# A change to a kernel

A Trainium2 kernel in Tile for eight cores. Each change is traced through the code before it is run; then its result is given, and at the end why.

## The inputs

From the reference program:

~~~python
kernel_name = 'mk_flamingo_gated_d1_seqx_r8_07eef5'
~~~

The reference program's inputs, by name, type and shape, before any split over the cores:

~~~text
x: bfloat16 [4, 256, 256]
ctx_512: bfloat16 [4, 1601, 64]
g_xattn: bfloat16 [1]
g_ffn: bfloat16 [1]
L0_xattn_Wq: bfloat16 [2048, 256]
L0_xattn_w_kc_q: bfloat16 [16, 128, 192]
L0_xattn_w_kc_kv: bfloat16 [16, 128, 64]
L0_xattn_W_qr: bfloat16 [16, 192, 64]
L0_xattn_W_kr: bfloat16 [16, 64, 64]
L0_xattn_Wo: bfloat16 [256, 2048]
L0_ffn_w1: bfloat16 [1024, 256]
L0_ffn_g1: bfloat16 [256]
L0_ffn_w2: bfloat16 [1024, 256]
L0_ffn_g2: bfloat16 [256]
L0_ffn_w3: bfloat16 [256, 1024]
L0_ffn_g3: bfloat16 [1024]
~~~

## The kernel

This version passes the check below.

~~~python
import math
import ml_dtypes
import numpy as np
import concourse.bass as bass
import concourse.tile as tile
from concourse import mybir
from concourse.masks import make_identity
F = mybir.dt.float32
B = mybir.dt.bfloat16
H16 = mybir.dt.float16
ACT = mybir.ActivationFunctionType
OP = mybir.AluOpType
X = mybir.AxisListType.X
ALL = ("core_a", "core_b", "hbm")
MAGIC = 1536.0
NT = 13
R = 124
L = 1601
C0 = 4
C1 = 9
def input_shard_spec():
    return {
        "x": (("core_a", "core_b"), "hbm", None),
        "ctx_512": (("core_a", "core_b"), None, None),
        "L0_xattn_Wq": (ALL, None),
        "L0_xattn_w_kc_q": (ALL, None, None),
        "L0_xattn_w_kc_kv": (ALL, None, None),
        "L0_xattn_W_qr": (ALL, None, None),
        "L0_xattn_W_kr": (ALL, None, None),
        "L0_xattn_Wo": (None, ALL),
        "L0_ffn_w1": (ALL, None),
        "L0_ffn_w2": (ALL, None),
        "L0_ffn_w3": (None, ALL),
    }
def _rows():
    p, t = np.meshgrid(np.arange(R), np.arange(NT), indexing="ij")
    return np.where(p < R - 1, NT * p + t, L - NT + t)
def _rope_table():
    inv = (1.0 / 10000.0 ** (np.arange(0, 64, 2, dtype=np.float32) / 64)).astype(np.float32)
    f = np.arange(L, dtype=np.float32)[:, None] * inv[None, :]
    sin = np.repeat(np.sin(f), 2, axis=-1)
    cos = np.repeat(np.cos(f), 2, axis=-1)
    sin[:, :32] = -sin[:, :32]
    tab = np.stack([cos, sin], axis=1)[_rows()]
    return np.ascontiguousarray(tab).astype(ml_dtypes.bfloat16)
def kernel(tc, ins, outs):
    nc = tc.nc
    groups = [list(range(8))]
    x_in = ins["x"][0, :, :]
    ctx_in = ins["ctx_512"][0, :, :]
    rope_d = nc.inline_tensor(_rope_table(), name="rope_c")
    with tc.sbuf_pool(name="sb", bufs=1) as sb, tc.sbuf_pool(name="pp", bufs=3) as ppool, tc.psum_pool(
        name="ps", bufs=1
    ) as ps:
        def s_tile(dtype=F):
            return ps.tile([128, 1024] if dtype == F else [128, 2048], dtype, tag="s", bufs=2, name="s")
        def b_tile(tag, dtype=F):
            return ps.tile([128, 512] if dtype == F else [128, 1024], dtype, tag=tag, name=tag)
        def flat(ap):
            names = "abcd"[: len(ap.shape) - 1]
            return ap.rearrange("p %s -> p (%s)" % (" ".join(names), " ".join(names)))
        order = tc.manual_schedule(
            engines={
                mybir.EngineType.PE,
                mybir.EngineType.DVE,
                mybir.EngineType.Activation,
                mybir.EngineType.Pool,
                mybir.EngineType.SP,
            }
        )
        order.__enter__()
        dz = sb.tile([128, 512], B, name="dz")
        nc.vector.memset(dz[:], 0.0)
        warm_t = [None]
        def warm_bank(tag):
            warm_t[0] = s_tile() if tag == "s" else b_tile(tag)
        def warm(n, cols, rhs=None):
            for _ in range(n):
                nc.tensor.matmul(
                    warm_t[0][:, 0:cols], dz[:, 0:128], dz[:, 0:cols] if rhs is None else rhs,
                    start=True, stop=True, skip_group_check=True,
                )
        warm_bank("avC")
        warm(5, 512)
        wq = sb.tile([128, 2, 256], B, name="wq")
        kcq = sb.tile([128, 2, 192], B, name="kcq")
        wqr = sb.tile([96, 2, 2, 64], B, name="wqr")
        wkr = sb.tile([128, 64], B, name="wkr")
        xt = sb.tile([128, 256], B, name="xt")
        kv = sb.tile([R, NT, 64], B, name="kv")
        rope = sb.tile([R, NT, 2, 64], B, name="rope")
        gx = sb.tile([128, 2], B, name="gx")
        g12 = sb.tile([128, 2, 256], B, name="g12")
        g3 = sb.tile([128, 1024], B, name="g3")
        kckv = sb.tile([128, 2, 64], B, name="kckv")
        wo = sb.tile([128, 2, 256], B, name="wo")
        wf = sb.tile([128, 3, 256], B, name="wf")
        ident = sb.tile([128, 128], B, name="ident")
        nc.sync.dma_start(out=wq[:], in_=ins["L0_xattn_Wq"][:, :].rearrange("(p s) d -> p s d", s=2))
        nc.scalar.dma_start(
            out=kcq[:],
            in_=ins["L0_xattn_w_kc_q"][:, :, :].rearrange("h k q -> (h k) q").rearrange("(p s) q -> p s q", s=2),
        )
        nc.gpsimd.dma_start(
            out=kv[R - 1 : R, :, :], in_=ctx_in[L - NT : L, :].rearrange("(p t) d -> p t d", p=1)
        )
        nc.sync.dma_start(out=xt[:], in_=x_in)
        nc.scalar.dma_start(out=wqr[:], in_=ins["L0_xattn_W_qr"][:, :, :].rearrange("h (p c) r -> p h c r", c=2))
        nc.gpsimd.dma_start(out=wkr[:], in_=ins["L0_xattn_W_kr"][:, :, :].rearrange("h d r -> (h d) r"))
        kv_src = ctx_in[0 : NT * (R - 1), :].rearrange("(p t) d -> p t d", t=NT)
        nc.sync.dma_start(out=kv[0 : R - 1, 0:C0, :], in_=kv_src[:, 0:C0, :])
        nc.scalar.preload_act_table_set("natural_log_exp_and_others")
        nc.sync.dma_start(out=rope[:, 0:C0], in_=rope_d[:, 0:C0, :, :])
        nc.sync.dma_start(out=kv[0 : R - 1, C0:NT, :], in_=kv_src[:, C0:NT, :])
        nc.sync.dma_start(out=rope[:, C0:NT], in_=rope_d[:, C0:NT, :, :])
        nc.sync.dma_start(out=wo[:], in_=ins["L0_xattn_Wo"][:, :].rearrange("(c p) k -> p c k", c=2))
        nc.sync.dma_start(out=kckv[:], in_=ins["L0_xattn_w_kc_kv"][:, :, :].rearrange("h k d -> k h d"))
        nc.sync.dma_start(out=wf[:, 0, :], in_=ins["L0_ffn_w1"][:, :])
        nc.sync.dma_start(out=wf[:, 1, :], in_=ins["L0_ffn_w2"][:, :])
        nc.sync.dma_start(
            out=wf[:, 2, :].rearrange("p (c k) -> p c k", c=2),
            in_=ins["L0_ffn_w3"][:, :].rearrange("(c p) k -> p c k", c=2),
        )
        nc.sync.dma_start(out=gx[:, 0:1], in_=ins["g_xattn"][:].partition_broadcast(128))
        nc.sync.dma_start(out=gx[:, 1:2], in_=ins["g_ffn"][:].partition_broadcast(128))
        for j, nm in enumerate(("L0_ffn_g1", "L0_ffn_g2")):
            nc.sync.dma_start(out=g12[:, j, :], in_=ins[nm][:].partition_broadcast(128))
        nc.sync.dma_start(out=g3[:], in_=ins["L0_ffn_g3"][:].partition_broadcast(128))
        make_identity(nc, ident[:])
        cst = sb.tile([128, 4], F, name="cst")
        for i, v in enumerate((1e-5, 1e-13, 0.5, -0.5)):
            nc.gpsimd.memset(cst[:, i : i + 1], v)
        magic = sb.tile([128, 1], F, name="magic")
        nc.gpsimd.memset(magic[:], MAGIC)
        lnk = sb.tile([128, 1], F, name="lnk")
        nc.gpsimd.memset(lnk[:], math.log(1.27e6))
        nmagic = sb.tile([128, 1], F, name="nmagic")
        nc.gpsimd.memset(nmagic[:], -MAGIC)
        kva = sb.tile([R, NT, 66], B, name="kva")
        nc.gpsimd.memset(kva[:, :, 64:66], 1.0)
        ones = sb.tile([128, 128], F, name="ones")
        nc.gpsimd.memset(ones[:], 1.0 / 262144.0)
        identh = sb.tile([128, 128], H16, name="identh")
        aown = sb.tile([128, 2, 128], B, name="aown")
        aev = sb.tile([128, 8, 2, 128], B, name="aev")
        bown = sb.tile([128, 1024], B, name="bown")
        bev = sb.tile([128, 8, 1024], B, name="bev")
        wabs = sb.tile([128, 3], F, name="wabs")
        sev = sb.tile([128, 8, 3], F, name="sev")
        wsend = sb.tile([128, 768], B, name="wsend")
        wev = sb.tile([128, 8, 768], B, name="wev")
        pid_v = nc.vector.partition_id()
        pid_g = nc.gpsimd.partition_id()
        coll = tc.collective(replica_groups=groups, shared_outs=[aev[:], sev[:], bev[:], wev[:]], sems=4)
        cc = coll.__enter__()
        sa, ss, sbb, sw = cc.sems
        st1 = sb.tile([128, 6], F, name="st1")
        mv1 = sb.tile([128, 2], F, name="mv1")
        rs1 = sb.tile([128, 2], F, name="rs1")
        xn = sb.tile([128, 256], B, name="xn")
        xnT = sb.tile([128, 2, 128], B, name="xnT")
        t1 = sb.tile([R, NT, 64], B, name="t1")
        t2 = sb.tile([R, NT, 64], B, name="t2")
        kvT = sb.tile([128, NT, 128], B, name="kvT")
        qT = sb.tile([128, 8, 128], B, name="qT")
        c1 = sb.tile([96, 2, 2, 256], B, name="c1")
        wT = sb.tile([128, 320], B, name="wT")
        m1 = sb.tile([96, 2, 128], B, name="m1")
        def rope_sin(t0, t1_):
            ts = slice(t0, t1_)
            nc.gpsimd.tensor_tensor(t2[:, ts, 0:32], kv[:, ts, 32:64], rope[:, ts, 1, 0:32], op=OP.mult)
            nc.gpsimd.tensor_tensor(t2[:, ts, 32:64], kv[:, ts, 0:32], rope[:, ts, 1, 32:64], op=OP.mult)
        def rope_cos(t0, t1_):
            ts = slice(t0, t1_)
            nc.vector.tensor_tensor(t1[:, ts, :], kv[:, ts, :], rope[:, ts, 0, :], op=OP.mult)
        def rope_add(t0, t1_):
            ts = slice(t0, t1_)
            nc.vector.tensor_tensor(kva[:, ts, 0:64], t1[:, ts, :], t2[:, ts, :], op=OP.add)
        def kvt_mm(t0, t1_, tag):
            kp = b_tile(tag, B)
            for t in range(t0, t1_):
                for j in range(2):
                    nc.tensor.transpose(
                        kp[64 * j : 64 * (j + 1), 128 * (t - t0) : 128 * (t - t0) + R], kva[:, t, 0:64], ident[0:R, 0:R]
                    )
            return kp[:, 0 : 128 * (t1_ - t0)].rearrange("p (t c) -> p t c", c=128)[:, :, 0:R]
        c1p = [b_tile("avA"), b_tile("avB")]
        for c in range(2):
            for s in range(2):
                for h in range(2):
                    nc.tensor.matmul(
                        c1p[h][0:96, 256 * c : 256 * (c + 1)],
                        kcq[64 * h : 64 * (h + 1), s, c::2],
                        wq[64 * h : 64 * (h + 1), s, :],
                        start=(s == 0),
                        stop=(s == 1),
                    )
        nc.vector.bn_stats(st1[:], xt[:])
        nc.vector.bn_aggr(mv1[:], st1[:])
        nc.scalar.activation(rs1[:, 0:1], mv1[:, 1:2], ACT.Ln, bias=cst[:, 0:1])
        nc.vector.tensor_copy(flat(c1[:, 1]), c1p[1][0:96, :])
        nc.scalar.copy(flat(c1[:, 0]), c1p[0][0:96, :])
        nc.scalar.activation(rs1[:, 1:2], rs1[:, 0:1], ACT.Exp, scale=-0.5)
        rope_sin(0, C0)
        wtp0 = b_tile("m", B)
        for h in range(2):
            nc.tensor.transpose(
                wtp0[:, 128 + 96 * h : 128 + 96 * (h + 1)],
                wqr[:, h, :, :].rearrange("p c r -> p (c r)"),
                ident[0:96, 0:96],
            )
        nc.tensor.transpose(wtp0[0:64, 0:128], wkr[:], ident[:])
        nc.tensor.transpose(wtp0[64:128, 0:128], wkr[:], ident[:])
        nc.vector.tensor_copy(wT[:], wtp0[:, 0:320])
        rope_cos(0, C0)
        warm(2, 256)
        m1p, m1q = s_tile(), s_tile()
        for h in range(2):
            for c, mp in ((0, m1p), (1, m1q)):
                nc.tensor.matmul(
                    mp[0:96, 64 * h : 64 * (h + 1)],
                    wT[64 * c : 64 * (c + 1), 128 + 96 * h : 128 + 96 * (h + 1)],
                    wT[64 * c : 64 * (c + 1), 64 * h : 64 * (h + 1)],
                    start=True,
                    stop=True,
                )
        nc.scalar.copy(m1[:, 1, :], m1q[0:96, 0:128])
        nc.vector.tensor_copy(m1[:, 0, :], m1p[0:96, 0:128])
        nc.vector.tensor_scalar(xn[:], xt[:], mv1[:, 0:1], rs1[:, 1:2], op0=OP.subtract, op1=OP.mult)
        rope_add(0, C0)
        warm(1, 256)
        ap_ = b_tile("avA")
        for h in range(2):
            for dc in range(2):
                for c in range(2):
                    nc.tensor.matmul(
                        ap_[:, 128 * dc + 64 * h : 128 * dc + 64 * (h + 1)],
                        c1[:, h, c, 128 * dc : 128 * (dc + 1)],
                        m1[:, c, 64 * h : 64 * (h + 1)],
                        start=(c == 0),
                        stop=(c == 1),
                    )
        xtp = b_tile("m", B)
        for c in range(2):
            nc.tensor.transpose(xtp[:, 128 * c : 128 * (c + 1)], xn[:, 128 * c : 128 * (c + 1)], ident[:])
        nc.scalar.copy(flat(xnT[:]), xtp[:, 0:256])
        nc.vector.tensor_copy(flat(aown[:]), ap_[:, 0:256])
        rope_cos(C0, C1)
        rope_sin(C0, C1)
        gt = sb.tile([128, 2], F, name="gt")
        gate = sb.tile([128, 2], F, name="gate")
        cc.remote_dma_broadcast_einops(
            aev[:].rearrange("p r c d -> p r (c d)"), flat(aown[:]), remote_sem=sa, repeat="R p f -> S p R f"
        )
        rope_sin(C1, NT)
        warm(2, 256)
        nc.scalar.copy(kvT[:, 0:C0, 0:R], kvt_mm(0, C0, "avB"))
        nc.gpsimd.tensor_scalar(gt[:], gx[:], 40.0, None, op0=OP.min)
        nc.scalar.activation(gt[:], gt[:], ACT.Exp, scale=2.0)
        nc.gpsimd.tensor_scalar(gt[:], gt[:], 1.0, None, op0=OP.add)
        warm(2, 256)
        qop = b_tile("m")
        for c in range(2):
            nc.tensor.matmul(qop[:, 0:128], aown[:, c, :], xnT[:, c, :], start=(c == 0), stop=(c == 1))
        rope_add(C0, C1)
        nc.vector.tensor_copy(qT[:, 0, :], qop[:, 0:128])
        warm(2, 512)
        kvt1 = kvt_mm(C0, C1, "avC")
        rope_cos(C1, NT)
        nc.gpsimd.tensor_copy(identh[:], ident[:])
        items = [(0, t) for t in range(NT)]
        items += [(j, t) for t in range(NT) for j in (1, 2)]
        items += [(j, t) for t in range(NT) for j in (3, 4)]
        items += [(j, t) for t in range(NT) for j in (5, 6)] + [(7, t) for t in range(NT)]
        units = [items[4 * u : 4 * u + 4] for u in range(len(items) // 4)]
        s_of, p_of = {}, {}
        ctxn = sb.tile([128, 16, 64], B, name="ctxn")
        rden = sb.tile([128, 16], F, name="rden")
        ctxT = sb.tile([128, 8, 128], B, name="ctxT")
        first_of_bank = set()
        banks = {}
        def scores(u):
            st = s_of[u] = s_tile()
            it = units[u]
            i = 0
            while i < 4:
                n = 1
                while i + n < 4 and it[i + n] == (it[i][0] + n, it[i][1]):
                    n += 1
                j, t = it[i]
                for par in range(2):
                    nc.tensor.matmul(
                        st[0:R, 512 * par + 128 * i : 512 * par + 128 * (i + n)],
                        kvT[64 * par : 64 * (par + 1), t, 0:R],
                        qT[64 * par : 64 * (par + 1), j : j + n, :],
                        start=True,
                        stop=True,
                    )
                i += n
        def exps(u):
            p = p_of[u] = ppool.tile([R, 2, 4, 128], B, name="p")
            nc.scalar.activation(flat(p[:]), s_of.pop(u)[0:R, :], ACT.Exp)
        def where(j):
            if j < 3:
                return "avA", 2 * j
            if j < 5:
                return "avB", 2 * (j - 3)
            return "avA2", 2 * (j - 5)
        def av(u):
            p = p_of.pop(u)
            for i, (j, t) in enumerate(units[u]):
                rows = R if t >= NT - 2 else R - 1
                key, o = where(j)
                fresh = key not in banks
                if fresh:
                    banks[key] = b_tile(key[0:3])
                for par in range(2):
                    nc.tensor.matmul(
                        banks[key][:, 65 * (o + par) : 65 * (o + par + 1)],
                        p[0:rows, par, i, :],
                        kva[0:rows, t, 0:65],
                        start=fresh and par == 0,
                        stop=t == NT - 1,
                        skip_group_check=True,
                    )
        def normalise(j0, n):
            key, o = where(j0)
            a3 = banks[key][:, 65 * o : 65 * (o + 2 * n)].rearrange("p (j d) -> p j d", d=65)
            hs = slice(2 * j0, 2 * (j0 + n))
            nc.vector.reciprocal(rden[:, hs].unsqueeze(2), a3[:, :, 64:65])
            nc.vector.tensor_tensor(
                ctxn[:, hs, :], a3[:, :, 0:64], rden[:, hs].unsqueeze(2).to_broadcast([128, 2 * n, 64]), op=OP.mult
            )
        def ctx_t(j0, n):
            cp = b_tile("m", B)
            for i in range(n):
                j = j0 + i
                nc.tensor.transpose(cp[:, 128 * i : 128 * (i + 1)], flat(ctxn[:, 2 * j : 2 * j + 2, :]), ident[:])
            nc.vector.tensor_copy(flat(ctxT[:, j0 : j0 + n, :]), cp[:, 0 : 128 * n])
        def b_of(j):
            return bown[:, :] if j == 0 else bev[:, j - 1, :]
        scores(0)
        exps(0)
        nc.vector.tensor_copy(kvT[:, C0:C1, 0:R], kvt1)
        rope_add(C1, NT)
        scores(1)
        kvt2 = kvt_mm(C1, NT, "avB")
        cc.wait_inc(sa, 16, acquire=[aev[:]])
        nc.vector.tensor_copy(aev[:, bass.ds(pid_v, 1), :, :], aev[:, 7:8, :, :])
        nc.vector.tensor_copy(kvT[:, C1:NT, 0:R], kvt2)
        def q_of(tag, j0, n):
            qp = b_tile(tag)
            for i in range(n):
                for c in range(2):
                    nc.tensor.matmul(
                        qp[:, 128 * i : 128 * (i + 1)], aev[:, j0 - 1 + i, c, :], xnT[:, c, :], start=(c == 0), stop=(c == 1)
                    )
            nc.vector.tensor_copy(flat(qT[:, j0 : j0 + n, :]), qp[:, 0 : 128 * n])
        q_of("m", 1, 2)
        ath = sb.tile([128, 3], F, name="ath")
        woT = sb.tile([128, 2, 256], B, name="woT")
        b32 = sb.tile([128, 256], F, name="b32")
        bs = sb.tile([128, 1], F, name="bs")
        def out_weights_a():
            wop = b_tile("m", B)
            for h in range(2):
                for c in range(2):
                    nc.tensor.transpose(
                        wop[:, (2 * h + c) * 128 : (2 * h + c + 1) * 128], wo[:, c, 128 * h : 128 * (h + 1)], ident[:]
                    )
            nc.vector.tensor_copy(flat(woT[:]), wop[:, 0:512])
        def gates():
            nc.vector.reciprocal(gt[:], gt[:])
            nc.gpsimd.tensor_scalar(gate[:], gt[:], -2.0, 1.0, op0=OP.mult, op1=OP.add)
        def out_weights_b():
            bp = b_tile("m")
            for h in range(2):
                nc.tensor.matmul(bp[64 * h : 64 * (h + 1), 0:256], kckv[:, h, :], woT[:, h, :], start=True, stop=True)
            nc.vector.tensor_scalar(
                b32[:], bp[:, 0:256], gate[:, 0:1], None, op0=OP.mult, op1=OP.add, accum_out=bs[:]
            )
            nc.gpsimd.tensor_copy(bown[:, 768:1024], b32[:])
            nc.vector.tensor_scalar(bs[:], bs[:], 1.0 / 256.0, None, op0=OP.mult)
            for j in range(2):
                nc.vector.scalar_tensor_tensor(
                    bown[:, 256 * j : 256 * (j + 1)], b32[:], bs[:], g12[:, j, :], op0=OP.subtract, op1=OP.mult
                )
            nc.vector.tensor_scalar(bown[:, 512:768], b32[:], bs[:], None, op0=OP.subtract)
            cc.remote_dma_broadcast_einops(bev[:], bown[:], remote_sem=sbb, repeat="R p f -> S p R f")
        smean = sb.tile([128, 3], F, name="smean")
        def weight_means():
            for j in range(3):
                nc.vector.tensor_reduce(
                    wabs[:, j : j + 1], wf[:, j, :], axis=X, op=OP.add, apply_absolute_value=True
                )
            cc.remote_dma_broadcast_einops(sev[:], wabs[:], remote_sem=ss, repeat="R p f -> S p R f")
        def ternary():
            cc.wait_inc(ss, 16, acquire=[sev[:]])
            ssum = sb.tile([128, 3], F, name="ssum")
            nc.vector.tensor_reduce(ssum[:], sev[:].rearrange("p r j -> p j r"), axis=X, op=OP.add)
            sp = b_tile("m")
            nc.tensor.matmul(sp[:, 0:3], ones[:], ssum[:], start=True, stop=True)
            nc.vector.tensor_copy(smean[:], sp[:, 0:3])
        th = sb.tile([128, 2, 3], F, name="th")
        lt = sb.tile([128, 3, 256], B, name="lt")
        tern = sb.tile([128, 3, 256], B, name="tern")
        def ternary_b():
            k_th = math.atanh(0.5)
            nc.vector.tensor_scalar(th[:, 1, :], smean[:], 1e-8, -k_th, op0=OP.add, op1=OP.mult)
            nc.vector.tensor_scalar(th[:, 0, :], smean[:], 1e-8, k_th, op0=OP.add, op1=OP.mult)
            for j in range(3):
                nc.vector.tensor_scalar(lt[:, j, :], wf[:, j, :], th[:, 1, j : j + 1], None, op0=OP.is_lt)
                nc.vector.scalar_tensor_tensor(
                    tern[:, j, :], wf[:, j, :], th[:, 0, j : j + 1], lt[:, j, :], op0=OP.is_gt, op1=OP.subtract
                )
        def ternary_c():
            wtp = b_tile("m", B)
            for j in range(3):
                for c in range(2):
                    nc.tensor.transpose(
                        wtp[:, (2 * j + c) * 128 : (2 * j + c + 1) * 128], tern[:, j, 128 * c : 128 * (c + 1)], ident[:]
                    )
            nc.vector.tensor_copy(wsend[:], wtp[:, 0:768])
            cc.remote_dma_broadcast_einops(wev[:], wsend[:], remote_sem=sw, repeat="R p f -> S p R f")
        def dequant():
            an = sb.tile([128, 3], F, name="an")
            ad = sb.tile([128, 3], F, name="ad")
            nc.gpsimd.tensor_scalar(ad[:], smean[:], -1.0, 1.0, op0=OP.mult, op1=OP.add)
            nc.vector.reciprocal(ad[:], ad[:])
            nc.gpsimd.tensor_scalar(an[:], smean[:], 1.0, None, op0=OP.add)
            nc.gpsimd.tensor_tensor(an[:], an[:], ad[:], op=OP.mult)
            nc.scalar.activation(ath[:], an[:], ACT.Ln)
            nc.gpsimd.tensor_scalar(ath[:], ath[:], 0.5, None, op0=OP.mult)
            nc.gpsimd.tensor_tensor(ath[:, 2:3], ath[:, 2:3], gate[:, 1:2], op=OP.mult)
        xhi = sb.tile([128, 4, 256], B, name="xhi")
        xlo = sb.tile([128, 3, 256], B, name="xlo")
        xf = sb.tile([128, 3, 256], F, name="xf")
        def residual():
            nc.vector.tensor_scalar(xf[:, 2, :], xt[:], mv1[:, 0:1], None, op0=OP.subtract)
            for j in range(2):
                nc.gpsimd.tensor_tensor(xf[:, j, :], xf[:, 2, :], g12[:, j, :], op=OP.mult)
            nc.gpsimd.tensor_copy(xhi[:, 0:3, :], xf[:])
            nc.gpsimd.tensor_copy(xhi[:, 3, :], xt[:])
        def residual_low():
            nc.gpsimd.tensor_tensor(xlo[:], xf[:], xhi[:, 0:3, :], op=OP.subtract)
        def o_start(part, o):
            if part == 2:
                nc.tensor.matmul(o[:, 256:512], ident[:], xhi[:, 3, :], start=False, stop=False, skip_group_check=True)
                return
            v = slice(0, 2) if part == 0 else slice(2, 3)
            n = 512 if part == 0 else 256
            nc.tensor.matmul(o[:, 0:n], ident[:], flat(xhi[:, v, :]), start=True, stop=False, skip_group_check=True)
        def o_low(part):
            v = slice(0, 2) if part == 0 else slice(2, 3)
            n = 512 if part == 0 else 256
            nc.tensor.matmul(
                o12[part][:, 0:n], ident[:], flat(xlo[:, v, :]), start=False, stop=False, skip_group_check=True
            )
        def o_add(part, o, j):
            a, b = ((0, 512), (512, 768), (768, 1024))[part]
            nc.tensor.matmul(
                o[:, 256:512] if part == 2 else o[:, 0 : b - a], ctxT[:, j, :], b_of(j)[:, a:b],
                start=False, stop=(j == 7), skip_group_check=True,
            )
        def b_arrived():
            cc.wait_inc(sbb, 16, acquire=[bev[:]])
            nc.gpsimd.tensor_copy(bev[:, bass.ds(nc.gpsimd.partition_id(), 1), :], bev[:, 7:8, :])
        o12 = [None, None]
        def begin_o(part, tag):
            o12[part] = b_tile(tag)
            o_start(part, o12[part])
        def add(*pj):
            return [lambda p=p, j=j: o_add(p, o12[p], j) for p, j in pj]
        todo = {
            0: [gates, residual, weight_means],
            1: [out_weights_a],
            3: [out_weights_b, residual_low],
            5: [lambda: q_of("avC", 3, 3)],
            6: [lambda: q_of("avB", 6, 2)],
            8: [ternary],
            9: [lambda: normalise(0, 3), ternary_b],
            11: [lambda: ctx_t(0, 3), b_arrived],
            12: [lambda: begin_o(0, "avC")],
            13: [lambda: o_low(0)],
            14: [ternary_c],
            15: add((0, 0)) + [dequant],
            16: add((0, 1)) + [lambda: normalise(3, 2)],
            17: add((0, 2)),
            18: [lambda: ctx_t(3, 2), lambda: begin_o(1, "avB"), lambda: o_low(1)],
            19: add((0, 3), (1, 0)),
            20: add((0, 4), (1, 1)),
            21: add((1, 2), (1, 3)),
            22: add((1, 4)) + [lambda: normalise(5, 2)],
            23: [lambda: ctx_t(5, 2)],
            24: add((0, 5), (0, 6), (1, 5), (1, 6)),
        }
        nu = len(units)
        for u in range(nu):
            if u + 1 < nu:
                exps(u + 1)
            if u + 2 < nu:
                scores(u + 2)
            if u < nu - 1:
                av(u)
            for f in todo.get(u, ()):
                f()
        av(nu - 1)
        warm_bank("s")
        normalise(7, 1)
        warm(2, 512)
        ctx_t(7, 1)
        o_add(1, o12[1], 7)
        o_add(0, o12[0], 7)
        cc.wait_inc(sw, 16, acquire=[wev[:]])
        coll.__exit__(None, None, None)
        o1, o2 = o12
        sqj = sb.tile([128, 256], B, name="sqj")
        vs = sb.tile([128, 4], F, name="vs")
        nc.scalar.activation(sqj[:], o2[:, 0:256], ACT.Square, accum_out=vs[:, 0:1])
        nc.scalar.activation(vs[:, 1:2], vs[:, 0:1], ACT.Ln, scale=(1.0 + 1e-8) / 256.0, bias=cst[:, 1:2])
        nc.scalar.activation(vs[:, 2:3], vs[:, 1:2], ACT.Exp, scale=-0.5, bias=lnk[:])
        am = sb.tile([128, 2], F, name="am")
        ra = sb.tile([128, 2], F, name="ra")
        sc = sb.tile([128, 2], F, name="sc")
        rr = sb.tile([128, 2], F, name="rr")
        for j in range(2):
            nc.vector.tensor_reduce(
                am[:, j : j + 1], o1[:, 256 * j : 256 * (j + 1)], axis=X, op=OP.max, apply_absolute_value=True
            )
        for j in range(2):
            nc.vector.reciprocal(ra[:, j : j + 1], am[:, j : j + 1])
        for j in range(2):
            nc.vector.tensor_scalar(sc[:, j : j + 1], ra[:, j : j + 1], 127.0, vs[:, 2:3], op0=OP.mult, op1=OP.min)
        o_start(2, o2)
        for j in range(8):
            o_add(2, o2, j)
        nc.scalar.preload_act_table_set("silu_and_others")
        qh = sb.tile([128, 2, 256], H16, name="qh")
        qqT = sb.tile([128, 4, 128], B, name="qqT")
        nc.vector.tensor_scalar(qh[:, 0, :], o1[:, 0:256], sc[:, 0:1], MAGIC, op0=OP.mult, op1=OP.add)
        nc.vector.tensor_scalar(qh[:, 1, :], o1[:, 256:512], sc[:, 1:2], MAGIC, op0=OP.mult, op1=OP.add)
        warm(1, 256)
        for j, tag in ((0, "m"), (1, "avA")):
            qtp = b_tile(tag, H16)
            for c in range(2):
                nc.tensor.transpose(
                    qtp[:, c * 128 : (c + 1) * 128], qh[:, j, 128 * c : 128 * (c + 1)], identh[:]
                )
            if j == 0:
                nc.vector.tensor_scalar(flat(qqT[:, 0:2, :]), qtp[:, 0:256], MAGIC, None, op0=OP.subtract)
                warm(1, 256)
            else:
                nc.vector.tensor_scalar(flat(qqT[:, 2:4, :]), qtp[:, 0:256], MAGIC, None, op0=OP.subtract)
        nc.vector.reciprocal(rr[:], sc[:])
        nc.vector.tensor_scalar(rr[:], rr[:], vs[:, 2:3], 1.0 / 1.27e6, op0=OP.mult, op1=OP.mult)
        nc.vector.tensor_tensor(rr[:], rr[:], ath[:, 0:2], op=OP.mult)
        uu = {}
        for j, n in ((0, 0), (0, 1), (1, 0), (1, 1)):
            u_ = uu[j, n] = s_tile() if n == 0 else b_tile("avA" if j == 0 else "avC")
            for c in range(2):
                nc.tensor.matmul(
                    u_[:, 0:512],
                    qqT[:, 2 * j + c, :],
                    wev[:, 4 * n : 4 * n + 4, (2 * j + c) * 128 : (2 * j + c + 1) * 128],
                    start=(c == 0),
                    stop=(c == 1),
                )
        sl = [sb.tile([128, 512], B, name="sl%d" % n) for n in range(2)]
        hh = [sb.tile([128, 512], B, name="hh%d" % n) for n in range(2)]
        hga = sb.tile([128, 2, 512], B, name="hga")
        hg = [hga[:, 0, :], hga[:, 1, :]]
        sq = sb.tile([128, 512], B, name="sq")
        ssq = sb.tile([128, 2], F, name="ssq")
        tm = sb.tile([128, 2], F, name="tm")
        x1 = sb.tile([128, 256], F, name="x1")
        nc.vector.tensor_copy(x1[:], o2[:, 256:512])
        for n in range(2):
            nc.scalar.activation(sl[n][:], uu[0, n][:, 0:512], ACT.Silu, scale=rr[:, 0:1])
            nc.vector.scalar_tensor_tensor(hh[n][:], uu[1, n][:, 0:512], rr[:, 1:2], sl[n][:], op0=OP.mult, op1=OP.mult)
        for n in range(2):
            nc.scalar.activation(sq[:], hh[n][:], ACT.Square, scale=1.0 / (32.0 * 1.27e6), accum_out=ssq[:, n : n + 1])
            nc.vector.tensor_tensor(hg[n], hh[n][:], g3[:, 512 * n : 512 * (n + 1)], op=OP.mult)
        nc.vector.tensor_reduce(tm[:, 0:1], flat(hga[:]), axis=X, op=OP.max, apply_absolute_value=True)
        warm_bank("s")
        warm(3, 512, hh[0][:])
        warm(3, 512, hh[1][:])
        warm(3, 512, hg[1])
        base = sb.tile([128, 1], F, name="base")
        lim = sb.tile([128, 1], F, name="lim")
        t3 = sb.tile([128, 2], F, name="t3")
        sc3 = sb.tile([128, 1], F, name="sc3")
        r3 = sb.tile([128, 2], F, name="r3")
        nc.gpsimd.tensor_scalar(base[:], ssq[:, 0:1], 1e-8 / 1.27e6**2, None, op0=OP.add)
        nc.gpsimd.tensor_tensor(base[:], base[:], ssq[:, 1:2], op=OP.add)
        nc.gpsimd.tensor_tensor(lim[:], base[:], cst[:, 3:4], op=OP.pow)
        nc.vector.reciprocal(t3[:, 1:2], tm[:, 0:1])
        nc.vector.tensor_scalar(sc3[:], t3[:, 1:2], 127.0, lim[:], op0=OP.mult, op1=OP.min)
        hq = [sb.tile([128, 256], H16, name="hq%d" % n) for n in range(4)]
        hT = [sb.tile([128, 2, 128], B, name="hT%d" % n) for n in range(4)]
        for n in (0, 1, 3, 2):
            src = hg[n // 2][:, 256 * (n % 2) : 256 * (n % 2 + 1)]
            if n == 2:
                nc.scalar.activation(hq[n][:], src, ACT.Identity, scale=sc3[:], bias=magic[:])
            else:
                nc.vector.tensor_scalar(hq[n][:], src, sc3[:], MAGIC, op0=OP.mult, op1=OP.add)
        yp = b_tile("avB")
        hps = {}
        for n, tag in ((0, "m"), (1, "avA"), (3, "avC"), (2, "s")):
            hp = hps[n] = s_tile(H16) if tag == "s" else b_tile(tag, H16)
            for r in range(2):
                nc.tensor.transpose(hp[:, 128 * r : 128 * (r + 1)], hq[n][:, 128 * r : 128 * (r + 1)], identh[:])
            if n == 2:
                nc.scalar.activation(flat(hT[n][:]), hp[:, 0:256], ACT.Identity, bias=nmagic[:])
            else:
                nc.vector.tensor_scalar(flat(hT[n][:]), hp[:, 0:256], MAGIC, None, op0=OP.subtract)
        for k, n in enumerate((0, 1, 3, 2)):
            for r in range(2):
                nc.tensor.matmul(
                    yp[:, 0:256], hT[n][:, r, :], wev[:, 2 * n + r, 512:768], start=(k + r == 0), stop=(k + r == 4)
                )
        nc.vector.reciprocal(r3[:, 0:1], sc3[:])
        nc.vector.tensor_scalar(r3[:, 0:1], r3[:, 0:1], lim[:], 1.0 / 1.27e6, op0=OP.mult, op1=OP.mult)
        nc.vector.tensor_tensor(r3[:, 0:1], r3[:, 0:1], ath[:, 2:3], op=OP.mult)
        y = sb.tile([128, 256], B, name="y")
        nc.vector.scalar_tensor_tensor(y[:], yp[:, 0:256], r3[:, 0:1], x1[:], op0=OP.mult, op1=OP.add)
        yev = sb.tile([128, 8, 256], B, name="yev")
        with tc.collective(replica_groups=groups, shared_outs=[yev[:]], sems=1) as cc2:
            (sy,) = cc2.sems
            cc2.remote_dma_broadcast_einops(yev[:], y[:], remote_sem=sy, repeat="R p f -> S p R f")
            cc2.wait_inc(sy, 16, acquire=[yev[:]])
        out = outs[0][:, :, :].rearrange("b s d -> (b s) d").rearrange("(r p) d -> p r d", r=8)
        nc.sync.dma_start(out=out, in_=yev[:])
        order.__exit__(None, None, None)
~~~

## The check

Each version is built for the chip and then run in the instruction-level simulator with its race detector on. The run must end, and the outputs must be finite and agree with the reference within bounds. A version can fail by a data race, a semaphore race, a deadlock, NaN or inf, wrong values, a read of memory that it has not written, or a refusal by the build. The simulator fills memory that was never written with NaN and refuses most reads of bytes that still belong to an earlier tile. Tile gives a tile its slot at its first write; tiles of one tag take their slots in the order in which the code first writes them, while other ready work may be reordered; a deadlock over slots is found when the kernel is built. The race detector takes semaphore waits and drains, with what follows from them, as order. Queue order serves between TensorE's matmuls and transposes, except in the row-tile case below; on another engine it does not order a compute instruction's write after an earlier compute instruction's read, whatever the distance. It also counts as data races, when nothing orders them, two engines on one PSUM bank and 32-partition quadrant, reads included; two matmuls from different row tiles of one tiling mode into one bank and quadrant; and two Pool instructions in which different Q7 cores both read or both write the same 16 partitions, the cores being counted from each operand's start partition. A wait on an engine's compute instruction covers its earlier compute instructions. Most reads of SBUF or PSUM bytes last written under another tensor's name are refused, padding included.

## Change 1, to the kernel above

~~~diff
--- before.py
+++ after.py
@@ -96,17 +96,17 @@
         wo = sb.tile([128, 2, 256], B, name="wo")
         wf = sb.tile([128, 3, 256], B, name="wf")
         ident = sb.tile([128, 128], B, name="ident")
-        nc.sync.dma_start(out=wq[:], in_=ins["L0_xattn_Wq"][:, :].rearrange("(p s) d -> p s d", s=2))
+        nc.sync.dma_start(out=wqr[:], in_=ins["L0_xattn_W_qr"][:, :, :].rearrange("h (p c) r -> p h c r", c=2))
         nc.scalar.dma_start(
             out=kcq[:],
             in_=ins["L0_xattn_w_kc_q"][:, :, :].rearrange("h k q -> (h k) q").rearrange("(p s) q -> p s q", s=2),
         )
+        nc.gpsimd.dma_start(out=wkr[:], in_=ins["L0_xattn_W_kr"][:, :, :].rearrange("h d r -> (h d) r"))
+        nc.sync.dma_start(out=wq[:], in_=ins["L0_xattn_Wq"][:, :].rearrange("(p s) d -> p s d", s=2))
+        nc.scalar.dma_start(out=xt[:], in_=x_in)
         nc.gpsimd.dma_start(
             out=kv[R - 1 : R, :, :], in_=ctx_in[L - NT : L, :].rearrange("(p t) d -> p t d", p=1)
         )
-        nc.sync.dma_start(out=xt[:], in_=x_in)
-        nc.scalar.dma_start(out=wqr[:], in_=ins["L0_xattn_W_qr"][:, :, :].rearrange("h (p c) r -> p h c r", c=2))
-        nc.gpsimd.dma_start(out=wkr[:], in_=ins["L0_xattn_W_kr"][:, :, :].rearrange("h d r -> (h d) r"))
         kv_src = ctx_in[0 : NT * (R - 1), :].rearrange("(p t) d -> p t d", t=NT)
         nc.sync.dma_start(out=kv[0 : R - 1, 0:C0, :], in_=kv_src[:, 0:C0, :])
         nc.scalar.preload_act_table_set("natural_log_exp_and_others")
@@ -184,6 +184,16 @@
                         kp[64 * j : 64 * (j + 1), 128 * (t - t0) : 128 * (t - t0) + R], kva[:, t, 0:64], ident[0:R, 0:R]
                     )
             return kp[:, 0 : 128 * (t1_ - t0)].rearrange("p (t c) -> p t c", c=128)[:, :, 0:R]
+        wtp0 = b_tile("m", B)
+        for h in range(2):
+            nc.tensor.transpose(
+                wtp0[:, 128 + 96 * h : 128 + 96 * (h + 1)],
+                wqr[:, h, :, :].rearrange("p c r -> p (c r)"),
+                ident[0:96, 0:96],
+            )
+        nc.tensor.transpose(wtp0[0:64, 0:128], wkr[:], ident[:])
+        nc.tensor.transpose(wtp0[64:128, 0:128], wkr[:], ident[:])
+        nc.vector.tensor_copy(wT[:], wtp0[:, 0:320])
         c1p = [b_tile("avA"), b_tile("avB")]
         for c in range(2):
             for s in range(2):
@@ -195,25 +205,6 @@
                         start=(s == 0),
                         stop=(s == 1),
                     )
-        nc.vector.bn_stats(st1[:], xt[:])
-        nc.vector.bn_aggr(mv1[:], st1[:])
-        nc.scalar.activation(rs1[:, 0:1], mv1[:, 1:2], ACT.Ln, bias=cst[:, 0:1])
-        nc.vector.tensor_copy(flat(c1[:, 1]), c1p[1][0:96, :])
-        nc.scalar.copy(flat(c1[:, 0]), c1p[0][0:96, :])
-        nc.scalar.activation(rs1[:, 1:2], rs1[:, 0:1], ACT.Exp, scale=-0.5)
-        rope_sin(0, C0)
-        wtp0 = b_tile("m", B)
-        for h in range(2):
-            nc.tensor.transpose(
-                wtp0[:, 128 + 96 * h : 128 + 96 * (h + 1)],
-                wqr[:, h, :, :].rearrange("p c r -> p (c r)"),
-                ident[0:96, 0:96],
-            )
-        nc.tensor.transpose(wtp0[0:64, 0:128], wkr[:], ident[:])
-        nc.tensor.transpose(wtp0[64:128, 0:128], wkr[:], ident[:])
-        nc.vector.tensor_copy(wT[:], wtp0[:, 0:320])
-        rope_cos(0, C0)
-        warm(2, 256)
         m1p, m1q = s_tile(), s_tile()
         for h in range(2):
             for c, mp in ((0, m1p), (1, m1q)):
@@ -224,8 +215,16 @@
                     start=True,
                     stop=True,
                 )
+        nc.vector.bn_stats(st1[:], xt[:])
+        nc.vector.bn_aggr(mv1[:], st1[:])
+        nc.scalar.activation(rs1[:, 0:1], mv1[:, 1:2], ACT.Ln, bias=cst[:, 0:1])
+        nc.vector.tensor_copy(flat(c1[:, 1]), c1p[1][0:96, :])
+        nc.scalar.copy(flat(c1[:, 0]), c1p[0][0:96, :])
         nc.scalar.copy(m1[:, 1, :], m1q[0:96, 0:128])
         nc.vector.tensor_copy(m1[:, 0, :], m1p[0:96, 0:128])
+        nc.scalar.activation(rs1[:, 1:2], rs1[:, 0:1], ACT.Exp, scale=-0.5)
+        rope_sin(0, C0)
+        rope_cos(0, C0)
         nc.vector.tensor_scalar(xn[:], xt[:], mv1[:, 0:1], rs1[:, 1:2], op0=OP.subtract, op1=OP.mult)
         rope_add(0, C0)
         warm(1, 256)
@@ -258,13 +257,11 @@
         nc.gpsimd.tensor_scalar(gt[:], gx[:], 40.0, None, op0=OP.min)
         nc.scalar.activation(gt[:], gt[:], ACT.Exp, scale=2.0)
         nc.gpsimd.tensor_scalar(gt[:], gt[:], 1.0, None, op0=OP.add)
-        warm(2, 256)
         qop = b_tile("m")
         for c in range(2):
             nc.tensor.matmul(qop[:, 0:128], aown[:, c, :], xnT[:, c, :], start=(c == 0), stop=(c == 1))
         rope_add(C0, C1)
         nc.vector.tensor_copy(qT[:, 0, :], qop[:, 0:128])
-        warm(2, 512)
         kvt1 = kvt_mm(C0, C1, "avC")
         rope_cos(C1, NT)
         nc.gpsimd.tensor_copy(identh[:], ident[:])
@@ -340,6 +337,7 @@
         def b_of(j):
             return bown[:, :] if j == 0 else bev[:, j - 1, :]
         scores(0)
+        warm(3, 512)
         exps(0)
         nc.vector.tensor_copy(kvT[:, C0:C1, 0:R], kvt1)
         rope_add(C1, NT)
@@ -422,13 +420,14 @@
                     )
             nc.vector.tensor_copy(wsend[:], wtp[:, 0:768])
             cc.remote_dma_broadcast_einops(wev[:], wsend[:], remote_sem=sw, repeat="R p f -> S p R f")
+        an = sb.tile([128, 3], F, name="an")
+        ad = sb.tile([128, 3], F, name="ad")
         def dequant():
-            an = sb.tile([128, 3], F, name="an")
-            ad = sb.tile([128, 3], F, name="ad")
             nc.gpsimd.tensor_scalar(ad[:], smean[:], -1.0, 1.0, op0=OP.mult, op1=OP.add)
             nc.vector.reciprocal(ad[:], ad[:])
             nc.gpsimd.tensor_scalar(an[:], smean[:], 1.0, None, op0=OP.add)
             nc.gpsimd.tensor_tensor(an[:], an[:], ad[:], op=OP.mult)
+        def dequant_b():
             nc.scalar.activation(ath[:], an[:], ACT.Ln)
             nc.gpsimd.tensor_scalar(ath[:], ath[:], 0.5, None, op0=OP.mult)
             nc.gpsimd.tensor_tensor(ath[:, 2:3], ath[:, 2:3], gate[:, 1:2], op=OP.mult)
@@ -486,12 +485,12 @@
             15: add((0, 0)) + [dequant],
             16: add((0, 1)) + [lambda: normalise(3, 2)],
             17: add((0, 2)),
-            18: [lambda: ctx_t(3, 2), lambda: begin_o(1, "avB"), lambda: o_low(1)],
-            19: add((0, 3), (1, 0)),
-            20: add((0, 4), (1, 1)),
-            21: add((1, 2), (1, 3)),
-            22: add((1, 4)) + [lambda: normalise(5, 2)],
-            23: [lambda: ctx_t(5, 2)],
+            18: [lambda: ctx_t(3, 2), lambda: begin_o(1, "avB")],
+            19: add((0, 3)) + [dequant_b],
+            20: add((0, 4)),
+            21: [lambda: o_low(1)] + add((1, 0)),
+            22: add((1, 1), (1, 2)) + [lambda: normalise(5, 2)],
+            23: [lambda: ctx_t(5, 2)] + add((1, 3), (1, 4)),
             24: add((0, 5), (0, 6), (1, 5), (1, 6)),
         }
         nu = len(units)
~~~

### Trace

1. The hunks, in order.
   - DMA issue order: `wqr` moves to SP first and `wkr` to Pool first, `wq` becomes SP second, `xt` moves to the Activation queue, and the last `kv` row goes after `wkr`. Same tiles and shapes.
   - The `wtp0` block (tag "m", four transposes, copy to `wT`) moves in front of the `c1p` matmuls (tags "avA", "avB").
   - The statistics, the `c1` copies, `rope_sin(0, C0)` and `rope_cos(0, C0)` move behind the `m1p`/`m1q` matmuls (tag "s"). One `warm(2, 256)` goes away.
   - The Exp to `rs1[:, 1:2]` and both rope calls now follow the `m1` copies.
   - `warm(2, 256)` before `qop` and `warm(2, 512)` before `kvt1` are removed.
   - `warm(3, 512)` is added after `scores(0)`.
   - `an`, `ad` are allocated outside `dequant`, and its tail becomes `dequant_b`.
   - `todo` 18 to 23: `o_low(1)`, the part-1 adds and `dequant_b` are placed anew.

2. DMA order. Is some tile now read before it is loaded? Every consumer (`wqr[:, h, :, :]`, `wkr[:]`, `xt[:]`, `kcq`, `wq`) comes later in the code, and Tile builds the read-after-write edges from the tile accesses. All are plain copies without cast or transpose, legal on SP, Activation and Pool. The partition counts (96 for `wqr`, 128 for `xt`) are unaltered. Closed by the tile dependencies.

3. The `wtp0` block moved up. It reads `ident`, filled on Pool by `make_identity`, which the code issues before this point, and Pool waits on nothing from PE there. It is the first tile of tag "m", and the next is `xtp`, written on PE much later. `wtp0` is last read by `nc.vector.tensor_copy(wT[:], wtp0[:, 0:320])`. DVE reaches that copy before the statistics, so `xtp` can get the slot. The columns written are 0:128 on both partition halves and 128:320 on all partitions, exactly what the copy reads. Closed.

4. `c1p`, `m1p`, `m1q`. PE runs the transposes, eight `c1p` matmuls, then four `m1` matmuls that need `wT`. DVE makes `wT` before any wait on `c1p`. Then DVE runs `bn_stats`, `bn_aggr`, the copy of `c1p[1]`, the copy of `m1p`. Activation runs Ln, the copy of `c1p[0]`, the copy of `m1q`, the Exp. Does any of these wait on something behind itself? Ln needs `mv1` from DVE's second step, `xn` needs the Exp, and PE needs nothing from `xn` before `xtp`. The chain goes forward. The slots for "s" are two, first written by `m1p` and `m1q`; `c1p` holds "avA" and "avB" until its copies, which stand before `ap_` ("avA") and `kvt_mm(0, C0, "avB")`. Closed. The moved `rope_sin` still precedes `rope_add(0, C0)`.

5. The warm matmuls. Which tile do they write? `warm` writes `warm_t[0][:, 0:cols]`, and `warm_t[0]` changes only in `warm_bank`. The first two calls are `warm_bank("avC")` at the top and `warm_bank("s")` after the unit loop. So every `warm` between these two writes one and the same tile, the first tile of tag "avC". `b_tile` takes `bufs` from the pool `ps`, which has `bufs=1`: one slot for "avC".

6. The writers of tag "avC" in code order after the change:
   - tile W: `warm(5, 512)`, then `warm(1, 256)` after `rope_add(0, C0)`, then `warm(2, 256)` before `kvt_mm(0, C0, "avB")`;
   - tile K: `kvt1 = kvt_mm(C0, C1, "avC")`, ten transposes into `kp`;
   - tile W again: `warm(3, 512)` after `scores(0)`;
   - later `q_of("avC", 3, 3)` and `begin_o(0, "avC")`.
   In the old code the last W access was `warm(2, 512)` directly before `kvt_mm(C0, C1, "avC")`, so W ended before K began. Now W is accessed on both sides of K's first write.

7. Can K still get its slot? A tile's release depends on all its accessors, the three matmuls of `warm(3, 512)` included. K's first transpose therefore needs the release of W, and that needs these matmuls complete. Both are TensorE instructions. `tc.manual_schedule(engines={... PE ...})` is opened before the first instruction and left at the end, so PE is scheduled in code order: K's transposes, then `scores(0)`, then `warm(3, 512)`. K waits on W's release, W's release waits on `warm(3, 512)`, and that stands behind K on PE's queue. This is a cycle of length two on a single engine.

8. Could a second slot or a reordering break it? `b_tile` passes no `bufs`, so one slot holds; only `s_tile` passes `bufs=2`. A tag change does not help: W is tagged "avC" through `warm_bank("avC")`, and K through the argument. Letting the warm matmuls run first would require PE to leave code order, which the manual schedule excludes. No `warm_bank` stands between `kvt1` and `scores(0)`; the added line is the bare `warm(3, 512)`. The suspicion follows through to a slot deadlock when the kernel is built.

9. The output of the removed `warm(2, 256)` and `warm(2, 512)` is never read. `qop` and the rest lose nothing.

10. `dequant` and `dequant_b`. `an` and `ad` are written in unit 15 by Pool and DVE; `ath` is written by Activation in unit 19 and then by Pool. `gate` is written in unit 0. `ath` is first read in the tail after the loop. Ln belongs to the loaded set `natural_log_exp_and_others`, as the name states. Closed.

11. The new `todo`. `begin_o(1, "avB")` at 18 takes the slot after `normalise(3, 2)` at 16 read the last score bank there. Part 1 is started with `start=True`, `o_low(1)` adds at 21, and the adds are j=0 at 21, 1 and 2 at 22, 3 and 4 at 23, 5 and 6 at 24, 7 at the end: eight, once each. Part 0 has 0, 1, 2, 3 (19), 4 (20), 5 and 6 (24), 7. `ctx_t(3, 2)` at 18 precedes j=3 and 4, `ctx_t(5, 2)` at 23 precedes j=5 and 6. Sums are complete.

12. Weighing. The arithmetic and data edges of the moved blocks hold. One fault stands: the stale warm tile of tag "avC" is written after its successor in a one-slot tag, on an engine held to code order. It does not depend on timing and is met at scheduling, before any run. The forecast is a deadlock over slots found by the build.

Verdict before the run: it deadlocks (chance of passing: 4 in 100).

### Result

The version deadlocked.

~~~text
concourse.bass_interp.DeadlockException: Deadlock detected!
Tile avC_273 (needed by I-274, InstMatmult from kernel.py::183) is waiting for a slot of tag 'avC' (without tag= or offset=, a tile's tag is its name) of pool 'ps' (bufs=1); all of that tag's slots are held by avC_107.
If the tiles on a line above must be live at the same time, raise bufs= for their tag or give some of them another tag.
Core 0, ins I-275, InstMatmult from kernel.py::183 deadlocked waiting for instruction I-274, InstMatmult from kernel.py::183 to start in instruction I-275
Core 0, ins I-276, InstMatmult from kernel.py::183 deadlocked waiting for instruction I-274, InstMatmult from kernel.py::183 to start in instruction I-276
Core 0, ins I-278, InstMatmult from kernel.py::183 deadlocked waiting for instruction I-275, InstMatmult from kernels/tile_own_2
~~~

## Trying a fix

Steps 6 and 7 found it: avC_273, needed by I-274, is K; avC_107, the holder of the one slot (bufs=1), is W. The added warm(3, 512) needs a fresh tile; tag "avA" is idle there, after ap_'s copy and before av(0).

~~~diff
--- before.py
+++ after.py
@@ -338,4 +338,5 @@
             return bown[:, :] if j == 0 else bev[:, j - 1, :]
         scores(0)
+        warm_bank("avA")
         warm(3, 512)
         exps(0)
~~~

W now ends at warm(2, 256), before K's first transpose, so K can take the slot. The new "avA" tile follows ap_, released by the copy to aown, and precedes the score bank of av(0), so both handovers run forward on PE. No further bank is used. The next warm comes only after warm_bank("s"). What remains is a fault hidden in the reordered head or in the moved adds; their traced edges hold, so a pass is likely. Chance of passing: 90 in 100.

The patched version passed the check.

The run confirms that the kernel with the added line builds and passes; the patched version was not run on a chip. The patch cures the fault and keeps every line of change 1. It adds no wait on another engine: the copy of `ap_` to `aown`, which frees the slot, already had to be done for the `qop` matmuls ahead on TensorE, and the next tile of the tag is first written by TensorE itself. The bank that the try calls the "score bank" of `av(0)` holds the sums that `av` writes. Tag "avB" would serve too, between the copy of `kvt_mm(0, C0, "avB")` and `kvt2`. No run tested the other hunks alone.

## Why change 1 failed

A tile's slot is free only after all its accessors, and `warm` goes on using the tile that the last `warm_bank` gave it. With one slot and TensorE held to code order by `tc.manual_schedule`, TensorE cannot first write a later tile of the tag between two of its own uses of the earlier one.

Before the change, the last warm on this tile, `warm(2, 512)`, stood before `kvt_mm(C0, C1, "avC")`, so its uses ended in time.

On a chip. The build stops while the instructions are being ordered, so no program exists and nothing reaches a chip.

The trace in hindsight. The forecast was right, and by the right cause. Steps 5 to 8 decided it: `warm_t[0]` is replaced only by `warm_bank`, the tag has one slot, and TensorE keeps code order. The ten transposes of step 6 recount correctly.

Step 11 has one false phrase: "read the last score bank there". At that point "avB" holds the sums written by `av`; scores go to tag "s".

Step 10's "first read in the tail" is false too: in unit 19 the two Pool operations of `dequant_b` already read `ath`. Step 8's "A tag change does not help" holds only for the tags as they stand: the message proposes another tag, and the repair gives the late warm one, "avA". The list in step 6 leaves out two later "avC" tiles of the tail, `uu[1, 1]` and `hps[3]`, which have no part in the cycle.

Step 3 rests on the body of `make_identity`, which is not printed.

The patched version keeps all of change 1 beside the one added line. Its pass therefore settles, for the check and for the hunks together, the doubts of steps 2 to 4 and 9 to 11: the DMA order, the moved blocks, `dequant_b` and the new `todo` entries.

To carry over. When a filler matmul is moved or added, find which tile its helper still holds, and check whether, on a code-ordered engine, later tiles of the same tag are first written between that tile's earlier and later uses and need its slot. With one slot, a single such tile is enough.
